# A change to a kernel

A Trainium2 kernel in raw Bass. Each change is traced through the code before it is run; then its result is given, and at the end why.

## The inputs

The reference program's inputs, by name, type and shape:

~~~text
x: float32 [8, 256, 128]
ctx_1024: float32 [8, 64, 128]
L0_attn_W_Q: float32 [16, 64, 128]
L0_attn_W_K: float32 [16, 64, 128]
L0_attn_W_V: float32 [16, 64, 128]
L0_attn_W_O: float32 [16, 128, 64]
L0_xattn_Wq: float32 [128, 128]
L0_xattn_bq: float32 [128]
L0_xattn_Wk: float32 [128, 128]
L0_xattn_bk: float32 [128]
L0_xattn_Wv: float32 [128, 128]
L0_xattn_bv: float32 [128]
L0_xattn_Wo: float32 [128, 128]
L0_xattn_bo: float32 [128]
L0_ffn_router_w: float32 [128, 14]
L0_ffn_rms_w: float32 [14, 128]
L0_ffn_w1: float32 [14, 128, 256]
L0_ffn_w2: float32 [14, 256, 128]
L0_ffn_rms_w_s: float32 [2, 128]
L0_ffn_w1_s: float32 [2, 128, 256]
L0_ffn_w2_s: float32 [2, 256, 128]
L1_attn_W_q: float32 [512, 128]
L1_attn_W_k: float32 [512, 128]
L1_attn_W_v: float32 [128, 128]
L1_attn_W_alpha_w: float32 [512, 128]
L1_attn_W_alpha_b: float32 [512]
L1_attn_W_o: float32 [128, 128]
L1_xattn_Wq: float32 [128, 128]
L1_ffn_router_w: float32 [64, 128]
L1_ffn_e_bias: float32 [64]
L1_ffn_Wg: float32 [64, 128, 64]
L1_ffn_Wu: float32 [64, 128, 64]
L1_ffn_Wd: float32 [64, 64, 128]
L1_ffn_SWg: float32 [128, 128]
L1_ffn_SWu: float32 [128, 128]
L1_ffn_SWd: float32 [128, 128]
~~~

## The kernel

This version passes the check below. Parts that the changes do not touch are left out, as marked.

~~~python
import math
from contextlib import ExitStack
import numpy as np
import concourse.bass as bass
from concourse import mybir
from concourse.alu_op_type import AluOpType as ALU
ACT = mybir.ActivationFunctionType
AX = mybir.AxisListType
F32 = mybir.dt.float32
F32R = mybir.dt.float32r
ds = bass.ds
B, S, D = 8, 256, 128
N = B * S
T = N // 128
SC = 64
CH = 512
NC_ = N // CH
H0, DH = 16, 64
PAIRS = H0 // 2
HX, DX = 16, 8
E0, E0R, HID = 16, 14, 256
H1 = 8
E1, I1, K1 = 64, 64, 8
LN_EPS, RMS_EPS, EPS = 1e-5, 1.1920929e-07, 1e-8
BIG = 1e30
def decoder_program(nc, a, out):
    CTX_PE = {"ck_ready": 1, "cv_ready": 2, "kn_ready": 3, "gt_ready": 4, "g2_ready": 5, "ke_ready": 6, "ve_ready": 7, "kk_ready": 8}
    CTX_ACT = {"ck_exp": 1, "cv_done": 2, "wq_hi": 3, "g2_done": 11, "ke_done": 12, "ve_done": 13, "kk_done": 14}
    CTX_DVE = {"ck_pos": 1, "ck_done": 2, "kn_sum": 3, "gbt_done": 4, "wq_lo": 5, "wr_split": 7}
    CTX_POOL = {"ck_neg": 1, "ck_sq": 2, "kn_done": 3}
    ctx = ExitStack()
    sems = {}
    def sem(name):
        if name not in sems:
            sems[name] = ctx.enter_context(nc.semaphore(name))
        return sems[name]
    def sb(name, shape, dt=F32, scope=ctx):
        return scope.enter_context(nc.sbuf_tensor(name, shape, dt))
    with ctx:
        PS = ctx.enter_context(nc.psum_tensor("PS", [128, 8 * CH], F32))
        def bank(n, w=CH, k=1):
            return PS[:, n * CH:n * CH + (k - 1) * CH + w]
        Xp = sb("Xp", [128, (B + 1) * S])
        X = Xp[:, S:].rearrange("p (t d) -> p t d", d=D)
# ... lines 45 to 51 left out
        scratch = sb("scratch", [128, 16])
# ... lines 53 to 73 left out
        wo1 = sb("wo1", [128, 128])
        wqe = sb("wqe", [128, 2, 128])
        BO = sb("BO", [128, 4, H1])
        KK = sb("KK", [128, B * SC])
# ... lines 78 to 86 left out
        wo1e = sb("wo1e", [128, 128])
# ... lines 88 to 95 left out
        VO = sb("VO", [128, 2, H0, 128], F32, sa)
        P = sb("P", [128, 4, 768], F32, sa)
        PT = sb("PT", [128, 2, 2, 384], F32, sa)
# ... lines 99 to 110 left out
        GBT = sb("GBT", [128, B, 128], F32, cx)
# ... lines 112 to 117 left out
        EQ = sb("EQ", [128, N], F32, sbs)
        RQ = sb("RQ", [128, N], F32, sbs)
        Q = sb("Q", [128, N], F32, sbs)
        SQ = sb("SQ", [128, N], F32, sbs)
        sbs.close()
        sc = ExitStack()
        XS = sb("XS", [128, T, 128], F32, sc)
        LT = sb("LT", [16, N], F32, sc)
# ... lines 126 to 130 left out
        RPL = sb("RPL", [128, T, 8], F32, sc)
        RP = sb("RP", [128, T, 20], F32, sc)
        GI = sb("GI", [128, T, 128], F32R, sc)
        SELT = sb("SELT", [128, N], F32R, sc)
# ... lines 135 to 139 left out
        SG = sb("SG", [128, 2, CH], F32, sc)
        Hf = sb("Hf", [128, 4, CH], F32, sc)
        HH = sb("HH", [128, 4, CH], F32R, sc)
        HL = sb("HL", [128, 4, CH], F32R, sc)
        OT = sb("OT", [128, N], F32, sc)
        sc.close()
        sd = ExitStack()
        VP = sb("VP", [128, N], F32, sd)
# ... lines 148 to 157 left out
        QS = sb("QS", [128, 2, CH], F32, sd1)
        PR = sb("PR", [128, 2, CH], F32, sd1)
        ZA = sb("ZA", [128, 2, CH], F32, sd1)
        ZR = sb("ZR", [128, 2, CH], F32, sd1)
        AB8 = sb("AB8", [H1, 2, N], F32, sd1)
        VS = sb("VS", [128, N], F32, sd1)
        sd1.close()
        R = H1 * S
        Wb = [sb(f"Wb{k}", [128, R], F32, sd) for k in range(2)]
        qb = sb("qb", [128, R], F32, sd)
        r0b = [sb(f"r0b{k}", [128, R], F32, sd) for k in range(2)]
        dfb = [sb(f"dfb{k}", [128, R], F32, sd) for k in range(2)]
        sgb = sb("sgb", [128, R], F32, sd)
        gb = [sb(f"gb{k}", [128, R], F32, sd) for k in range(2)]
        rb = sb("rb", [128, R], F32, sd)
        sd.close()
        se = ExitStack()
        XTf = sb("XTf", [128, N], F32, se)
        SE = sb("SE", [128, T, SC], F32, se)
        PE_T = sb("PE_T", [64, N], F32, se)
# ... lines 178 to 181 left out
        FL = sb("FL", [64, N], F32, sf)
        SCo = sb("SCo", [128, T, E1], F32, sf)
        SF = sb("SF", [128, T, E1], F32, sf)
# ... lines 185 to 192 left out
        GS = sb("GS", [128, T, 12], F32, sf)
        F8 = sb("F8", [128, T, 8], F32, sf)
        FR = sb("FR", [128, T, 8], F32, sf)
        GR = sb("GR", [128, T, 12], F32, sf)
        gm = sb("gm", [128, T, 8], F32, sf)
        FM = sb("FM", [128, T, E1], F32, sf)
        FRP = sb("FRP", [128, T, E1], F32, sf)
# ... lines 200 to 207 left out
        FG = sb("FG", [128, 2, CH], F32, sf)
        FU = sb("FU", [128, 2, CH], F32, sf)
        FH = sb("FH", [128, 4, CH], F32, sf)
        FHH = sb("FHH", [128, 4, CH], F32R, sf)
        FHL = sb("FHL", [128, 4, CH], F32R, sf)
        OT1 = sb("OT1", [128, N], F32, sf)
        sf.close()
        NEG = -3e38
        ab_dram = nc.dram_tensor("ab_dram", (2, H1, N), F32).ap()
        block = ctx.enter_context(nc.Block())
        def piece(q):
            r, h = q // 2, q % 2
            return (h * 128, 128) if r == 0 else (256 + h * 256, 256)
        def scores(par, q):
            r, h = q // 2, q % 2
            c = (2 * par + r) * CH + h * (128 if r == 0 else 256)
            return PS[:, c:c + (128 if r == 0 else 256)]
        PTP = bank(4, CH, 2).rearrange("p (a c) -> p a c", a=2)[:, :, 0:384]
        UB, OB = bank(6), bank(7)
        STEPS = 2 * PAIRS
        def ln_pool(pool, n):
            pool.wait_ge(sem("ln_mv"), T * (n + 1))
            pool.tensor_scalar(ms[:, :], mv[:, :, 1], LN_EPS, None, ALU.add).then_inc(sem("ln_ms"), 1)
            pool.wait_ge(sem("ln_ms"), n + 1)
            pool.tensor_tensor(rs[:, :], ms[:, :], neghalf[:, :], ALU.pow).then_inc(sem("ln_rs"), 1)
        def ln_vector(dve, n, src=None):
            src = src or (lambda t: X[:, t, :])
            for t in range(T):
                dve.bn_stats(st[:, t, :], src(t)).then_inc(sem("ln_st"), 1)
            for t in range(T):
                dve.wait_ge(sem("ln_st"), T * n + t + 1)
                dve.bn_aggr(mv[:, t, :], st[:, t, :]).then_inc(sem("ln_mv"), 1)
            dve.wait_ge(sem("ln_rs"), n + 1)
            for t in range(T):
                dve.tensor_scalar(X[:, t, :], src(t), mv[:, t, 0:1], rs[:, t:t + 1],
                                  ALU.subtract, ALU.mult).then_inc(sem("ln_x"), 1)
        def ln_lo(dve, n):
            with dve.Fori(0, NC_) as c:
                dve.wait_ge(sem("ln_hi"), NC_ * n + c + 1)
                dve.tensor_tensor(XTl[:, ds(c * CH, CH)], PS[:, ds(c * CH, CH)],
                                  XTh[:, ds(c * CH, CH)].bitcast(F32), ALU.subtract).then_inc(sem("ln_lo"), 1)
        def ln_tensor(pe, n, src=None, ready=None):
            for t in range(T):
                if ready:
                    pe.wait_ge(sem(ready), t + 1)
                else:
                    pe.wait_ge(sem("ln_x"), T * n + t + 1)
                r = pe.transpose(bank(t // 4)[:, t % 4 * 128:t % 4 * 128 + 128], (src or X)[:, t, :], ident[:, :])
                if t % 4 == 3:
                    r.then_inc(sem("ln_T"), 1)
        def ln_hi(act, n):
            with act.Fori(0, NC_) as c:
                act.wait_ge(sem("ln_T"), NC_ * n + c + 1)
                act.activation(XTh[:, ds(c * CH, CH)], PS[:, ds(c * CH, CH)], ACT.Copy).then_inc(sem("ln_hi"), 1)
        @block.sync
        def _(sp):
            sp.dma_start(ctxT[:, :], a["ctxT"]).then_inc(sem("ctx_in"), 16)
            sp.dma_start(wx[:, :, :], a["wx"]).then_inc(sem("ctx_in"), 16)
            sp.dma_start(brow[:, :], a["brow"]).then_inc(sem("ctx_in"), 16)
            sp.dma_start(bq[:, :], a["bq"]).then_inc(sem("ctx_in"), 16)
            for n in "qkvo":
                sp.dma_start(w64[n][:, :, :], a["w64" + n]).then_inc(sem("w64_in"), 16)
            sp.dma_start(xall[:, 0:N], a["xT"]).then_inc(sem("xT_in"), 16)
            sp.dma_start(X, a["x"]).then_inc(sem("x_in"), 16)
            sp.dma_start(wr_in[:, :], a["wr0"]).then_inc(sem("wr_in"), 16)
            for name, dst in (("wd", wd_in), ("abias", abias), ("wo1", wo1), ("wqe", wqe), ("wr1", wr1_in),
                              ("ebias", ebias), ("wsh", wsh)):
                sp.dma_start(dst[tuple([slice(None)] * len(dst.shape))], a[name]).then_inc(sem("l1_in"), 16)
            sp.wait_ge(sem("x_added"), NC_)
            sp.dma_start(rw[:, :], a["rw"]).then_inc(sem("rw_in"), 16)
            with sp.Fori(0, E0 // 2) as i:
                for s in range(2):
                    sp.wait_ge(sem("w_split"), i * 2 + s + 2)
                    sp.dma_start(W0[s][:, :], a["w12"][ds(i * 2 + s, 1), :, :].rearrange("o p n -> p (o n)")).then_inc(sem(f"w_in{s}"), 16)
            sp.wait_ge(sem("ab_done"), 2 * NC_)
            sp.dma_start(ab_dram.rearrange("n h t -> h n t"), AB8[:, :, :]).then_inc(sem("ab_out"), 16)
            sp.wait_ge(sem("ab_out"), 16)
            sp.dma_start(AB64[:, :, :], ab_dram.rearrange("n h (b t) -> (h b) n t", b=B)).then_inc(sem("ab_in"), 16)
            sp.wait_ge(sem("x_added"), 2 * NC_ + NC_)
            with sp.Fori(0, E1 // 4) as i:
                for s in range(2):
                    sp.wait_ge(sem("f_split"), i * 2 + s + 1)
                    sp.dma_start(W3[s][:, :], a["w3"][ds(i * 2 + s, 1), :, :].rearrange("o p n -> p (o n)")).then_inc(sem(f"w_in{s}"), 16)
            for c in range(NC_):
                sp.wait_ge(sem("ln_x"), 5 * T + 4 * c + 4)
                sp.dma_start(out[:, 4 * c:4 * c + 4, :], X[:, 4 * c:4 * c + 4, :]).then_inc(sem("out_done"), 16)
            sp.wait_ge(sem("out_done"), 16 * NC_)
        @block.gpsimd
        def _(pool):
# ... lines 297 to 323 left out
            def divide(g, k):
                slot, par = (k - 1) % 4, (k - 1) % 2
                pool.wait_ge(sem("rl_done"), g + 1)
                for r, w in ((0, 128), (1, 256)):
                    v = P[:, slot, 256 * r:256 * r + 2 * w].rearrange("p (h c) -> p h c", h=2)
                    f = rl[:, par, 2 * r:2 * r + 2].rearrange("p (h o) -> p h o", o=1).to_broadcast([128, 2, w])
                    last = pool.tensor_tensor(v, v, f, ALU.mult)
                last.then_inc(sem("norm_done"), 1)
# ... lines 332 to 342 left out
                pool.wait_ge(sem("q_elu"), c + 1)
                pool.tensor_tensor(SQ[:, cc], Q[:, cc], Q[:, cc], ALU.mult).then_inc(sem("q_sq"), 1)
            ln_pool(pool, 1)
            pool.wait_ge(sem("ln_rs"), 2)
            pool.tensor_tensor(ms[:, :], mv[:, :, 1], rs[:, :], ALU.mult).then_inc(sem("rms"), 1)
            pool.wait_ge(sem("rms"), 1)
            pool.tensor_tensor(ms[:, :], ms[:, :], rs[:, :], ALU.mult).then_inc(sem("rms"), 1)
# ... lines 350 to 367 left out
            with pool.Fori(0, E0 // 2) as i:
                for s in range(2):
# ... lines 370 to 375 left out
                    pool.tensor_tensor(W0h[s][:, :], W0[s][:, :], ones[:, 0:1].to_broadcast([128, 2 * HID]),
                                       ALU.mult).then_inc(sem("w_rounded"), 1)
                    pool.tensor_copy(esel[s][:, :], sel2[:, ds(e, 1)].to_broadcast([128, 128]).bitcast(F32R)).then_inc(sem("w_sel"), 1)
                    pool.wait_ge(sem("w_rounded"), e + 1)
                    pool.tensor_tensor(W0l[s][:, :], W0[s][:, :], W0h[s][:, :].bitcast(F32), ALU.subtract).then_inc(sem("w_split"), 1)
            ln_pool(pool, 2)
            for v in range(16):
                pool.wait_ge(sem("z_ln"), v + 1)
                pool.wait_ge(sem("z_pos"), v + 1)
                pool.tensor_tensor(ZR[:, v % 2, :], ZR[:, v % 2, :], ZA[:, v % 2, :], ALU.add).then_inc(sem("z_sp"), 1)
# ... lines 386 to 389 left out
            for k in range(2):
                pool.memset(gb[k][:, :], 0.0).then_inc(sem("floor_done"), 1)
            pool.memset(Wb[1][:, :], 0.0).then_inc(sem("w_copied"), 2)
            pool.memset(r0b[1][:, :], 0.0).then_inc(sem("signed_done"), 1)
            pool.wait_ge(sem("floor_done"), 2)
            def floor_terms(g, par):
                pool.wait_ge(sem("sgn_done"), g + 1)
                pool.wait_ge(sem("abs_done"), g + 1)
                pool.tensor_tensor(dfb[par][:, :], dfb[par][:, :], sgb[:, :], ALU.mult).then_inc(sem("signed_done"), 1)
                pool.wait_ge(sem("signed_done"), g + 2)
                pool.wait_ge(sem("scan2_done"), g + 1)
                later = lambda x: x[:, :].rearrange("p (h t) -> p h t", h=H1)[:, :, 1:]
                pool.tensor_tensor(later(gb[par]), later(dfb[par]), later(r0b[par]), ALU.add).then_inc(sem("floor_done"), 1)
            with pool.Fori(0, B // 2) as i:
                for k in range(2):
                    floor_terms(i * 2 + k, k)
            ln_pool(pool, 3)
            pool.wait_ge(sem("es_step"), 5 + 1)
            pool.tensor_tensor(SE[:, :, :], SE[:, :, :], el[:, :].rearrange("p (t o) -> p t o", o=1).to_broadcast([128, T, SC]),
                               ALU.mult).then_inc(sem("e_prob"), 1)
            ln_pool(pool, 4)
            pool.wait_ge(sem("x_added"), 2 * NC_ + NC_)
            pool.memset(GS[:, :, :], NEG).then_inc(sem("f_init"), 1)
            pool.memset(FR[:, :, :], NEG).then_inc(sem("f_init"), 1)
            pool.memset(FH[:, 3, :], 0.0).then_inc(sem("fh_done"), 1)
# ... lines 415 to 417 left out
            pool.memset(W3l[1][:, :].bitcast(F32), 0.0).then_inc(sem("f_init"), 1)
            pool.memset(scratch[:, 1:2], 0.0).then_inc(sem("fg_done"), 2)
            pool.memset(scratch[:, 2:3], 0.0).then_inc(sem("ft_done"), 2)
            pool.memset(scratch[:, 3:4], 0.0).then_inc(sem("fdown_done"), 8)
# ... lines 422 to 434 left out
        def _(act):
# ... lines 436 to 455 left out
            def split_x(b, slot):
                act.activation(xh[slot][:, :], xall[:, ds(b * S, S)] if not isinstance(b, int) else xall[:, b * S:b * S + S],
                               ACT.Copy).then_inc(sem("xh_done"), 1)
# ... lines 459 to 461 left out
            def exps(g, k):
                par, slot = (k - 1) % 2, (k - 1) % 4
                for q in range(4):
                    c, w = piece(q)
                    act.wait_ge(sem("masked"), g * 4 + q + 1)
                    last = act.activation(P[:, slot, c:c + w], P[:, slot, c:c + w], ACT.Exp, scale=-1.0,
                                          bias=mn[:, par, q:q + 1], accum_out=ls[:, par, q:q + 1])
                last.then_inc(sem("exp_done"), 1)
# ... lines 470 to 489 left out
                act.activation(EQ[:, c * CH:c * CH + CH], bank(4 + c), ACT.Ln, scale=float(DX)).then_inc(sem("q_ln"), 1)
                act.wait_ge(sem("q_ln"), c + 1)
                act.activation(EQ[:, c * CH:c * CH + CH], EQ[:, c * CH:c * CH + CH], ACT.Exp, scale=-0.5).then_inc(sem("q_inv"), 1)
            act.wait_ge(sem("rms"), 4)
            for t in range(T):
                act.wait_ge(sem("ln_x"), T + t + 1)
                act.activation(XS[:, t, :], X[:, t, :], ACT.Copy, scale=rs2[:, t:t + 1]).then_inc(sem("xs_done"), 1)
            ln_hi(act, 1)
# ... lines 498 to 505 left out
            def round_h(U, k):
                act.wait_ge(sem("h_done"), U + 2)
                act.activation(HH[:, (k - 1) % 4, :], Hf[:, (k - 1) % 4, :], ACT.Copy).then_inc(sem("hh_done"), 1)
            with act.Fori(0, E0 // 2) as i:
                for k in range(16):
                    U = i * 16 + k
# ... lines 512 to 517 left out
                act.wait_ge(sem("down_done"), E0 * 8 + 3 + 16)
                act.activation(OT[:, c * CH:c * CH + CH], bank(c), ACT.Copy).then_inc(sem("experts_out"), 1)
            ln_hi(act, 2)
            for v in range(16):
                j, p = v % 4, v % 2
                act.wait_ge(sem("dq_ready"), v + 1)
                if v >= 2:
# ... lines 525 to 543 left out
            def head_selector(b, slot):
                src = (sel2[:, ds(b, 64)] if not isinstance(b, int) else sel2[:, b:b + 64]).bitcast(F32)
                act.activation(dsel[slot][:, :, :], src.rearrange("p (h k) -> p h k", k=B)[:, :, 0:1].to_broadcast([128, H1, 128]),
                               ACT.Copy).then_inc(sem("dsel_done"), 1)
            head_selector(0, 0)
            act.wait_ge(sem("w_copied"), 2)
            with act.Fori(0, B // 2) as i:
                for k in range(2):
                    g = i * 2 + k
                    act.wait_ge(sem("scan2_done"), g + 1)
                    for r in range(4):
                        act.wait_ge(sem("w_bc"), g * 4 + r + 1)
                        act.activation(Wb[k][:, r * CH:r * CH + CH], bank(r % 2), ACT.Copy).then_inc(sem("w_copied"), 1)
                    act.wait_ge(sem("u_bc"), g * 4 + 1)
                    head_selector(g + 1, 1 - k)
                    act.wait_ge(sem("signed_done"), g + 1)
                    act.wait_ge(sem("scan1_done"), g + 1)
                    act.activation(sgb[:, :], r0b[k][:, :], ACT.Sign, bias=tiny[:, 0:1]).then_inc(sem("sgn_done"), 1)
                    act.wait_ge(sem("diff_done"), g + 1)
                    act.activation(dfb[k][:, :], dfb[k][:, :], ACT.Abs).then_inc(sem("abs_done"), 1)
            for c in range(NC_):
                act.wait_ge(sem("ln_T"), 3 * NC_ + c + 1)
                act.activation(XTf[:, c * CH:c * CH + CH], bank(c), ACT.Copy).then_inc(sem("ln_hi"), 1)
            act.wait_ge(sem("es_step"), 3 + 1)
            act.activation(SE[:, :, :], SE[:, :, :], ACT.Exp).then_inc(sem("e_exp"), 1)
            for c in range(NC_):
                act.wait_ge(sem("e_T"), c + 1)
                act.activation(PE_T[:, c * CH:c * CH + CH], bank(c)[0:64, :], ACT.Copy).then_inc(sem("e_pt"), 1)
            ln_hi(act, 4)
            for c in range(NC_):
                act.wait_ge(sem("router_T"), NC_ + c + 1)
                act.activation(FL[:, c * CH:c * CH + CH], bank(4 + c)[0:64, :], ACT.Copy).then_inc(sem("router_out"), 1)
            act.wait_ge(sem("logits_T"), 1 + 1)
# ... lines 577 to 587 left out
            def round_f(U, k):
                act.wait_ge(sem("fh_done"), U + 1)
                act.activation(FHH[:, (k - 1) % 4, :], FH[:, (k - 1) % 4, :], ACT.Copy).then_inc(sem("fhh_done"), 1)
            act.wait_ge(sem("sh_down"), NC_)
            with act.Fori(0, E1 // 4) as i:
                for k in range(8):
                    U = i * 8 + k
# ... lines 595 to 603 left out
        def _(dve):
# ... lines 605 to 651 left out
            def split_x(b, slot):
                dve.tensor_tensor(xl[slot][:, :], xall[:, ds(b * S, S)] if not isinstance(b, int) else xall[:, b * S:b * S + S],
                                  xh[slot][:, :].bitcast(F32), ALU.subtract).then_inc(sem("xl_done"), 1)
# ... lines 655 to 662 left out
            def mask_and_max(g, k):
                par, slot = (k - 1) % 2, (k - 1) % 4
                dve.wait_ge(sem("s_ready"), g + 1)
                dve.memset(scratch[:, 5:6], 0.0)
                for q in range(4):
                    c, w = piece(q)
                    dve.tensor_tensor_reduce(out=P[:, slot, c:c + w], in0=scores(par, q), in1=cmask[:, 256 - w:256],
                                             scale=1.0, scalar=3e38, op0=ALU.add, op1=ALU.min,
                                             accum_out=mn[:, par, q:q + 1]).then_inc(sem("masked"), 1)
            def invert(g, k):
                par = (k - 1) % 2
                dve.wait_ge(sem("exp_done"), g + 1)
                dve.reciprocal(rl[:, par, :], ls[:, par, :]).then_inc(sem("rl_done"), 1)
            def copy_pt(g, k):
                dve.wait_ge(sem("t_ready"), g + 1)
                dve.tensor_copy(PT[:, k % 2, :, :], PTP).then_inc(sem("pt_done"), 1)
            def add_out(b, g):
                dve.wait_ge(sem("pv_done"), g + 1)
                x = Xp[:, ds(b * S, S)] if not isinstance(b, int) else Xp[:, b * S:b * S + S]
                dve.tensor_tensor(x, x, OB[:, 0:256], ALU.add).then_inc(sem("acc_free"), 1)
# ... lines 683 to 695 left out
            G = B * PAIRS
# ... lines 697 to 721 left out
            dve.wait_ge(sem("x_added"), NC_)
            ln_vector(dve, 1)
            ln_lo(dve, 1)
            dve.wait_ge(sem("rms"), 4)
            dve.reciprocal(lm[:, :], rs2[:, :]).then_inc(sem("g_step"), 1)
            dve.wait_ge(sem("g_step"), 1)
            dve.wait_ge(sem("logits_T"), 1)
# ... lines 729 to 767 left out
            def rest_h(U, k):
                dve.wait_ge(sem("hh_done"), U + 1)
                dve.tensor_tensor(HL[:, (k - 1) % 4, :], Hf[:, (k - 1) % 4, :], HH[:, (k - 1) % 4, :].bitcast(F32),
                                  ALU.subtract).then_inc(sem("hl_done"), 1)
            with dve.Fori(0, E0 // 2) as i:
                for k in range(16):
                    U = i * 16 + k
# ... lines 775 to 780 left out
            dve.wait_ge(sem("experts_T"), NC_)
            ln_vector(dve, 2, lambda t: bank(4 + t // 4)[:, t % 4 * 128:t % 4 * 128 + 128])
            ln_lo(dve, 2)
            for v in range(16):
                j, p = v % 4, v % 2
                dve.wait_ge(sem("qs_done"), v + 1)
                dve.wait_ge(sem("dk_ready"), v + 1)
# ... lines 788 to 820 left out
            dve.tensor_tensor(WUr[64:128, :, :], wu[:, :, :], WUr[0:64, :, :].bitcast(F32), ALU.subtract).then_inc(sem("wu_done"), 1)
            dve.memset(scratch[:, 6:7], 0.0).then_inc(sem("qr_done"), 1)
            dve.memset(scratch[:, 7:8], 0.0).then_inc(sem("u_bc"), 1)
            dve.memset(scratch[:, 8:9], 0.0).then_inc(sem("scan2_done"), 1)
            dve.memset(scratch[:, 9:10], 0.0).then_inc(sem("y_done"), 1)
            def last_scan(g, par):
                dve.wait_ge(sem("floor_done"), g + 2)
                dve.wait_ge(sem("y_done"), g + 1)
                dve.tensor_tensor_scan(rb[:, :], Wb[1 - par][:, :], gb[1 - par][:, :], 0.0, ALU.mult, ALU.add).then_inc(sem("scan2_done"), 1)
            dve.wait_ge(sem("w_copied"), 2)
            dve.wait_ge(sem("signed_done"), 1)
            with dve.Fori(0, B // 2) as i:
                for k in range(2):
                    g = i * 2 + k
                    for r in range(4):
                        dve.wait_ge(sem("u_bc"), g * 4 + r + 2)
                        v = VP[:, ds(g * S, S)].rearrange("p (o t) -> p o t", o=1).to_broadcast([128, 2, S])
                        dve.tensor_tensor(qb[:, r * CH:r * CH + CH].rearrange("p (h t) -> p h t", h=2),
                                          bank(2).rearrange("p (h t) -> p h t", h=2), v, ALU.mult).then_inc(sem("qr_done"), 1)
                    dve.wait_ge(sem("qr_done"), g * 4 + 5)
                    dve.wait_ge(sem("w_copied"), g * 4 + 6)
                    dve.wait_ge(sem("y_done"), g + 1)
                    dve.wait_ge(sem("floor_done"), g + 1)
                    dve.tensor_tensor_scan(r0b[k][:, :], Wb[k][:, :], qb[:, :], 0.0, ALU.mult, ALU.add).then_inc(sem("scan1_done"), 1)
                    dve.wait_ge(sem("scan1_done"), g + 1)
                    dve.scalar_tensor_tensor(dfb[k][:, :], qb[:, :], -2.0, r0b[k][:, :], ALU.mult, ALU.add).then_inc(sem("diff_done"), 1)
                    last_scan(g, k)
            last_scan(B, 0)
            dve.wait_ge(sem("y_done"), B + 2)
            for c in range(NC_):
                x = Xp[:, S + c * CH:S + c * CH + CH]
                dve.tensor_tensor(x, x, bank(4 + c), ALU.add).then_inc(sem("x_added"), 1)
            dve.wait_ge(sem("x_added"), NC_ + NC_)
            ln_vector(dve, 3)
            dve.wait_ge(sem("es_ready"), 1)
            sc_ = bank(4, CH, 2).rearrange("p (b r s) -> p b r s", b=B, r=2)
            sev = SE[:, :, :].rearrange("p (b r) s -> p b r s", r=2)
            dve.tensor_tensor(sev[:, :, 0, :], sc_[:, :, 0, :], cmask[:, 128:192].rearrange("p (o s) -> p o s", o=1)
# ... lines 859 to 872 left out
            dve.wait_ge(sem("x_added"), 2 * NC_ + NC_)
            ln_vector(dve, 4)
            ln_lo(dve, 4)
            nf = [0]
            def link(ins):
                nf[0] += 1
                ins.then_inc(sem("f_step"), 1)
                dve.wait_ge(sem("f_step"), nf[0])
# ... lines 881 to 932 left out
            def rest_f(U, k):
                dve.wait_ge(sem("fhh_done"), U + 1)
                dve.tensor_tensor(FHL[:, (k - 1) % 4, :], FH[:, (k - 1) % 4, :], FHH[:, (k - 1) % 4, :].bitcast(F32),
                                  ALU.subtract).then_inc(sem("fhl_done"), 1)
            dve.wait_ge(sem("sh_hl"), NC_)
            dve.wait_ge(sem("sh_down"), NC_)
            with dve.Fori(0, E1 // 4) as i:
                for k in range(8):
                    U = i * 8 + k
# ... lines 942 to 952 left out
        def _(pe):
# ... lines 954 to 995 left out
            def mm3(dst, l, r, start=True, stop=True, skip=False):
                pe.matmul(dst, l[0], r[0], start=start, stop=False, skip_group_check=skip)
                pe.matmul(dst, l[0], r[1], start=False, stop=False, skip_group_check=skip)
                return pe.matmul(dst, l[1], r[0], start=False, stop=stop, skip_group_check=skip)
            def project_u(g, k):
                b, p = k // PAIRS, k % PAIRS
                for h in range(2):
                    w = slice((2 * p + h) * 128, (2 * p + h) * 128 + 128)
                    last = mm3(UB[:, h * S:h * S + S], (Mh[:, w], Ml[:, w]), (xh[b][:, :], xl[b][:, :]))
                last.then_inc(sem("u_ready"), 1)
            def transposes(g, k):
                slot = (k - 2) % 4
                pe.wait_ge(sem("norm_done"), g + 1)
                pe.wait_ge(sem("pt_done"), g + 1)
                for h in range(2):
                    for j, c in enumerate((h * 128, 256 + h * 256, 384 + h * 256)):
                        last = pe.transpose(bank(4 + h)[:, j * 128:j * 128 + 128], P[:, slot, c:c + 128], ident[:, :])
                last.then_inc(sem("t_ready"), 1)
            def weighted_sums(g, k, turn=None):
                p, par = (k - 3) % PAIRS, (k - 3) % 2
                pe.wait_ge(sem("pt_done"), g + 1)
                if p == 0:
                    pe.wait_ge(sem("acc_free"), turn * 2 + k // PAIRS + 2)
                for h in range(2):
                    for dst, blk, half in ((0, 0, 0), (128, 1, 0), (128, 2, 1)):
                        first = p == 0 and h == 0 and dst == 0
                        last = pe.matmul(OB[:, dst:dst + 128], PT[:, par, h, blk * 128:blk * 128 + 128],
                                         VO[:, half, 2 * p + h, :], start=first, stop=(p == PAIRS - 1 and h == 1),
                                         skip_group_check=True)
                last.then_inc(sem("pv_done"), 1)
# ... lines 1026 to 1057 left out
                pe.wait_ge(sem("ln_lo"), c + 1)
                mm3(bank(c), (wqh[:, :], wql[:, :]), (XTh[:, cc], XTl[:, cc])).then_inc(sem("q_ready"), 1)
            for c in range(NC_):
                pe.wait_ge(sem("q_sq"), c + 1)
                pe.matmul(bank(4 + c), blockones[:, :], SQ[:, c * CH:c * CH + CH], start=True, stop=True).then_inc(sem("q_norm"), 1)
            for c in range(NC_):
                pe.wait_ge(sem("q_done"), c + 1)
                for t in range(4 * c, 4 * c + 4):
                    dst = bank(c)[:, t % 4 * 128:t % 4 * 128 + 128]
                    pe.matmul(dst, Q[:, t * 128:t * 128 + 128], G2[:, t // 2, :], start=True, stop=False)
                    last = pe.matmul(dst, ones[0:1, :], brow[0:1, 256:384], start=False, stop=True)
                last.then_inc(sem("b_out"), 1)
            pe.wait_ge(sem("x_added"), NC_)
            ln_tensor(pe, 1, XS, "xs_done")
            pe.wait_ge(sem("ctx_dve"), CTX_DVE["wr_split"])
            for c in range(NC_):
                cc = slice(c * CH, c * CH + CH)
                pe.wait_ge(sem("ln_lo"), NC_ + c + 1)
                mm3(bank(4 + c), (wrh[:, :], wrl[:, :]), (XTh[:, cc], XTl[:, cc])).then_inc(sem("router_T"), 1)
            for t in range(T):
# ... lines 1078 to 1085 left out
            def residual(done):
                for t in range(T):
                    pe.matmul(bank(t // 4)[:, t % 4 * 128:t % 4 * 128 + 128], X[:, t, :], ident[:, :],
                              start=t % 4 == 0, stop=True, skip_group_check=True)
            residual(None)
            pe.wait_ge(sem("gates_out"), NC_)
            def down(U, k):
                s, c, n = (k - 3) // 8 % 2, (k - 3) // 2 % 4, (k - 3) % 2
                w = slice(HID + n * 128, HID + n * 128 + 128)
                pe.wait_ge(sem("hl_done"), U + 1)
                return mm3(bank(c), (W0h[s][:, w], W0l[s][:, w]), (HH[:, (k - 3) % 4, :], HL[:, (k - 3) % 4, :]),
                           start=False, skip=True).then_inc(sem("down_done"), 1)
            pe.wait_ge(sem("w2_zero"), 2)
            pe.wait_ge(sem("sel2_done"), 1)
            with pe.Fori(0, E0 // 2) as i:
                for k in range(16):
                    s, c, n = k // 8, k // 2 % 4, k % 2
                    cc = slice(c * CH, c * CH + CH)
                    U = i * 16 + k
# ... lines 1105 to 1118 left out
                if t % 4 == 3:
                    last.then_inc(sem("experts_T"), 1)
            ln_tensor(pe, 2)
            def head_sums(v):
                j, p = v % 4, v % 2
                pe.wait_ge(sem("pr_done"), v + 1)
                if j == 0 and v:
                    pe.wait_ge(sem("ab_done"), 2 * (v // 4))
                pe.matmul(bank(6)[0:H1, :], BO[:, j, :], PR[:, p, :], start=j == 0, stop=j == 3).then_inc(sem("b_sum"), 1)
                pe.wait_ge(sem("z_sp"), v + 1)
                last = pe.matmul(bank(7)[0:H1, :], BO[:, j, :], ZR[:, p, :], start=j == 0, stop=j == 3).then_inc(sem("a_sum"), 1)
            pe.wait_ge(sem("l1_split"), 3)
            pe.wait_ge(sem("bo_done"), 1)
# ... lines 1132 to 1135 left out
                    pe.wait_ge(sem("ln_lo"), 2 * NC_ + (c + 1) + (0 if c == 0 else 0))
                for n, what in enumerate(("dq_ready", "dk_ready", "dz_ready")):
                    if v == 0:
                        pe.wait_ge(sem("ln_lo"), 3 * NC_)
# ... lines 1140 to 1150 left out
                cc = slice(c * CH, c * CH + CH)
                w = slice(3 * CH, 3 * CH + 128)
                mm3(bank(c), (wdh[:, w], wdl[:, w]), (XTh[:, cc], XTl[:, cc])).then_inc(sem("dv_ready"), 1)
            def out_product(g, par):
                pe.wait_ge(sem("scan2_done"), g + 2)
                for t in range(2):
                    c0 = 3 * CH + S + g * S + t * 128
                    dst = PS[:, c0:c0 + 128] if isinstance(c0, int) else PS[:, ds(c0, 128)]
                    for h in range(H1):
                        tok = slice(h * S + t * 128, h * S + t * 128 + 128)
                        pe.matmul(dst, r0b[1 - par][:, tok], wo1[:, :], start=h == 0, stop=False)
                        last = pe.matmul(dst, rb[:, tok], wo1e[:, :], start=False, stop=h == H1 - 1)
                last.then_inc(sem("y_done"), 1)
            pe.wait_ge(sem("wu_done"), 1)
            pe.wait_ge(sem("vp_done"), 2 * NC_)
            pe.wait_ge(sem("ab_done"), 2 * NC_)
            pe.wait_ge(sem("y_done"), 1)
            with pe.Fori(0, B // 2) as i:
                for k in range(2):
                    g = i * 2 + k
# ... lines 1171 to 1176 left out
                        pe.wait_ge(sem("qr_done"), g * 4 + r + 1)
                        for h in range(2):
                            last = pe.matmul(bank(2)[:, h * S:h * S + S], dsel[k][:, 2 * r + h, :], WUr[:, 1, :], start=True, stop=True)
                        last.then_inc(sem("u_bc"), 1)
                    out_product(g, k)
            out_product(B, 0)
            ln_tensor(pe, 3)
            for t in range(T):
                pe.wait_ge(sem("ln_hi"), 3 * NC_ + t // 4 + 1)
                b = t // 2
                last = pe.matmul(bank(4 + t // 8)[:, t % 8 * SC:t % 8 * SC + SC], XTf[:, t * 128:t * 128 + 128], KK[:, b * SC:b * SC + SC],
# ... lines 1188 to 1198 left out
                if t % 4 == 3:
                    last.then_inc(sem("e_out"), 1)
            ln_tensor(pe, 4)
            for c in range(NC_):
                cc = slice(c * CH, c * CH + CH)
                pe.wait_ge(sem("ln_lo"), 3 * NC_ + c + 1)
                mm3(bank(4 + c), (wr1h[:, :], wr1l[:, :]), (XTh[:, cc], XTl[:, cc])).then_inc(sem("router_T"), 1)
            for t in range(T):
# ... lines 1207 to 1210 left out
            def shared_down(c):
                pe.wait_ge(sem("sh_hl"), c + 1)
                mm3(bank(c), (wshh[:, 256:384], wshl[:, 256:384]), (FHH[:, c % 2, :], FHL[:, c % 2, :]),
                    start=False, skip=True).then_inc(sem("sh_down"), 1)
# ... lines 1215 to 1232 left out
            def f_down(U, k):
                s, c = (k - 2) // 4 % 2, (k - 2) % 4
                pe.wait_ge(sem("fhl_done"), U + 1)
                mm3(bank(c), (W3h[s][:, 256:384], W3l[s][:, 256:384]), (FHH[:, (k - 2) % 4, :], FHL[:, (k - 2) % 4, :]),
                    start=False, skip=True).then_inc(sem("fdown_done"), 1)
            with pe.Fori(0, E1 // 4) as i:
                for k in range(8):
                    s, c = k // 4, k % 4
                    cc = slice(c * CH, c * CH + CH)
                    U = i * 8 + k
# ... lines 1243 to 1282 left out
def kernel(**inputs):
    import concourse.bacc as bacc
    from concourse.bass_utils import run_bass_kernel_spmd
    nc = bacc.Bacc("TRN2", target_bir_lowering=False, num_devices=1)
    arrays = host_layout({k: np.asarray(v) for k, v in inputs.items()})
    drams = {k: nc.dram_tensor("in_" + k, m.shape, mybir.dt.from_np(m.dtype), kind="ExternalInput").ap()
             for k, m in arrays.items()}
    out = nc.dram_tensor("out", (128, T, D), F32, kind="ExternalOutput").ap()
    decoder_program(nc, drams, out)
    got = run_bass_kernel_spmd(nc, [{"in_" + k: m for k, m in arrays.items()}], core_ids=[0])
    return got.results[0]["out"].transpose(1, 0, 2).reshape(B, S, D)
~~~

## The check

Each version is built for the chip and then run in the instruction-level simulator with its race detector on. The run must end, and the outputs must be finite and agree with the reference within bounds. A version can fail by a data race, a semaphore race, a deadlock, NaN or inf, wrong values, a read of memory that it has not written, or a refusal by the build. The simulator fills memory that was never written with NaN and refuses most reads of bytes that still belong to an earlier tile.

## Change 1, to the kernel above

~~~diff
--- before.py
+++ after.py
@@ -23,7 +23,7 @@
 E1, I1, K1 = 64, 64, 8
 LN_EPS, RMS_EPS, EPS = 1e-5, 1.1920929e-07, 1e-8
 BIG = 1e30
-def decoder_program(nc, a, out):
+def decoder_program(nc, a, out, stop=99):
     CTX_PE = {"ck_ready": 1, "cv_ready": 2, "kn_ready": 3, "gt_ready": 4, "g2_ready": 5, "ke_ready": 6, "ve_ready": 7, "kk_ready": 8}
     CTX_ACT = {"ck_exp": 1, "cv_done": 2, "wq_hi": 3, "g2_done": 11, "ke_done": 12, "ve_done": 13, "kk_done": 14}
     CTX_DVE = {"ck_pos": 1, "ck_done": 2, "kn_sum": 3, "gbt_done": 4, "wq_lo": 5, "wr_split": 7}
@@ -169,7 +169,7 @@
         dfb = [sb(f"dfb{k}", [128, R], F32, sd) for k in range(2)]
         sgb = sb("sgb", [128, R], F32, sd)
         gb = [sb(f"gb{k}", [128, R], F32, sd) for k in range(2)]
-        rb = sb("rb", [128, R], F32, sd)
+        rb = [sb(f"rb{k}", [128, R], F32, sd) for k in range(2)]
         sd.close()
         se = ExitStack()
         XTf = sb("XTf", [128, N], F32, se)
@@ -270,19 +270,32 @@
             sp.dma_start(xall[:, 0:N], a["xT"]).then_inc(sem("xT_in"), 16)
             sp.dma_start(X, a["x"]).then_inc(sem("x_in"), 16)
             sp.dma_start(wr_in[:, :], a["wr0"]).then_inc(sem("wr_in"), 16)
+            def stop_here(n):
+                sp.wait_ge(sem("ln_lo"), 4 * n)
+                sp.wait_ge(sem("ln_x"), 16 * n)
+                sp.dma_start(out, X).then_inc(sem("out_done"), 16)
+                sp.wait_ge(sem("out_done"), 16)
             for name, dst in (("wd", wd_in), ("abias", abias), ("wo1", wo1), ("wqe", wqe), ("wr1", wr1_in),
                               ("ebias", ebias), ("wsh", wsh)):
                 sp.dma_start(dst[tuple([slice(None)] * len(dst.shape))], a[name]).then_inc(sem("l1_in"), 16)
+            if stop <= 2:
+                return stop_here(stop)
             sp.wait_ge(sem("x_added"), NC_)
             sp.dma_start(rw[:, :], a["rw"]).then_inc(sem("rw_in"), 16)
             with sp.Fori(0, E0 // 2) as i:
                 for s in range(2):
                     sp.wait_ge(sem("w_split"), i * 2 + s + 2)
                     sp.dma_start(W0[s][:, :], a["w12"][ds(i * 2 + s, 1), :, :].rearrange("o p n -> p (o n)")).then_inc(sem(f"w_in{s}"), 16)
+            if stop <= 3:
+                return stop_here(stop)
             sp.wait_ge(sem("ab_done"), 2 * NC_)
             sp.dma_start(ab_dram.rearrange("n h t -> h n t"), AB8[:, :, :]).then_inc(sem("ab_out"), 16)
             sp.wait_ge(sem("ab_out"), 16)
             sp.dma_start(AB64[:, :, :], ab_dram.rearrange("n h (b t) -> (h b) n t", b=B)).then_inc(sem("ab_in"), 16)
+            if stop <= 4:
+                return stop_here(stop)
+            if stop <= 5:
+                return stop_here(stop)
             sp.wait_ge(sem("x_added"), 2 * NC_ + NC_)
             with sp.Fori(0, E1 // 4) as i:
                 for s in range(2):
@@ -343,6 +356,8 @@
                 pool.wait_ge(sem("q_elu"), c + 1)
                 pool.tensor_tensor(SQ[:, cc], Q[:, cc], Q[:, cc], ALU.mult).then_inc(sem("q_sq"), 1)
             ln_pool(pool, 1)
+            if stop <= 2:
+                return
             pool.wait_ge(sem("ln_rs"), 2)
             pool.tensor_tensor(ms[:, :], mv[:, :, 1], rs[:, :], ALU.mult).then_inc(sem("rms"), 1)
             pool.wait_ge(sem("rms"), 1)
@@ -379,6 +394,8 @@
                     pool.wait_ge(sem("w_rounded"), e + 1)
                     pool.tensor_tensor(W0l[s][:, :], W0[s][:, :], W0h[s][:, :].bitcast(F32), ALU.subtract).then_inc(sem("w_split"), 1)
             ln_pool(pool, 2)
+            if stop <= 3:
+                return
             for v in range(16):
                 pool.wait_ge(sem("z_ln"), v + 1)
                 pool.wait_ge(sem("z_pos"), v + 1)
@@ -391,6 +408,7 @@
                 pool.memset(gb[k][:, :], 0.0).then_inc(sem("floor_done"), 1)
             pool.memset(Wb[1][:, :], 0.0).then_inc(sem("w_copied"), 2)
             pool.memset(r0b[1][:, :], 0.0).then_inc(sem("signed_done"), 1)
+            pool.memset(rb[0][:, :], 0.0).then_inc(sem("scan2_done"), 1)
             pool.wait_ge(sem("floor_done"), 2)
             def floor_terms(g, par):
                 pool.wait_ge(sem("sgn_done"), g + 1)
@@ -404,10 +422,14 @@
                 for k in range(2):
                     floor_terms(i * 2 + k, k)
             ln_pool(pool, 3)
+            if stop <= 4:
+                return
             pool.wait_ge(sem("es_step"), 5 + 1)
             pool.tensor_tensor(SE[:, :, :], SE[:, :, :], el[:, :].rearrange("p (t o) -> p t o", o=1).to_broadcast([128, T, SC]),
                                ALU.mult).then_inc(sem("e_prob"), 1)
             ln_pool(pool, 4)
+            if stop <= 5:
+                return
             pool.wait_ge(sem("x_added"), 2 * NC_ + NC_)
             pool.memset(GS[:, :, :], NEG).then_inc(sem("f_init"), 1)
             pool.memset(FR[:, :, :], NEG).then_inc(sem("f_init"), 1)
@@ -490,6 +512,9 @@
                 act.activation(EQ[:, c * CH:c * CH + CH], bank(4 + c), ACT.Ln, scale=float(DX)).then_inc(sem("q_ln"), 1)
                 act.wait_ge(sem("q_ln"), c + 1)
                 act.activation(EQ[:, c * CH:c * CH + CH], EQ[:, c * CH:c * CH + CH], ACT.Exp, scale=-0.5).then_inc(sem("q_inv"), 1)
+            if stop <= 2:
+                ln_hi(act, 1)
+                return
             act.wait_ge(sem("rms"), 4)
             for t in range(T):
                 act.wait_ge(sem("ln_x"), T + t + 1)
@@ -518,6 +543,8 @@
                 act.wait_ge(sem("down_done"), E0 * 8 + 3 + 16)
                 act.activation(OT[:, c * CH:c * CH + CH], bank(c), ACT.Copy).then_inc(sem("experts_out"), 1)
             ln_hi(act, 2)
+            if stop <= 3:
+                return
             for v in range(16):
                 j, p = v % 4, v % 2
                 act.wait_ge(sem("dq_ready"), v + 1)
@@ -557,10 +584,13 @@
                     act.wait_ge(sem("u_bc"), g * 4 + 1)
                     head_selector(g + 1, 1 - k)
                     act.wait_ge(sem("signed_done"), g + 1)
-                    act.wait_ge(sem("scan1_done"), g + 1)
+                    act.wait_ge(sem("scan1_done"), g + 2)
                     act.activation(sgb[:, :], r0b[k][:, :], ACT.Sign, bias=tiny[:, 0:1]).then_inc(sem("sgn_done"), 1)
-                    act.wait_ge(sem("diff_done"), g + 1)
+                    act.wait_ge(sem("diff_done"), g + 2)
                     act.activation(dfb[k][:, :], dfb[k][:, :], ACT.Abs).then_inc(sem("abs_done"), 1)
+            if stop <= 4:
+                ln_hi(act, 3)
+                return
             for c in range(NC_):
                 act.wait_ge(sem("ln_T"), 3 * NC_ + c + 1)
                 act.activation(XTf[:, c * CH:c * CH + CH], bank(c), ACT.Copy).then_inc(sem("ln_hi"), 1)
@@ -570,6 +600,8 @@
                 act.wait_ge(sem("e_T"), c + 1)
                 act.activation(PE_T[:, c * CH:c * CH + CH], bank(c)[0:64, :], ACT.Copy).then_inc(sem("e_pt"), 1)
             ln_hi(act, 4)
+            if stop <= 5:
+                return
             for c in range(NC_):
                 act.wait_ge(sem("router_T"), NC_ + c + 1)
                 act.activation(FL[:, c * CH:c * CH + CH], bank(4 + c)[0:64, :], ACT.Copy).then_inc(sem("router_out"), 1)
@@ -722,6 +754,8 @@
             dve.wait_ge(sem("x_added"), NC_)
             ln_vector(dve, 1)
             ln_lo(dve, 1)
+            if stop <= 2:
+                return
             dve.wait_ge(sem("rms"), 4)
             dve.reciprocal(lm[:, :], rs2[:, :]).then_inc(sem("g_step"), 1)
             dve.wait_ge(sem("g_step"), 1)
@@ -781,6 +815,8 @@
             dve.wait_ge(sem("experts_T"), NC_)
             ln_vector(dve, 2, lambda t: bank(4 + t // 4)[:, t % 4 * 128:t % 4 * 128 + 128])
             ln_lo(dve, 2)
+            if stop <= 3:
+                return
             for v in range(16):
                 j, p = v % 4, v % 2
                 dve.wait_ge(sem("qs_done"), v + 1)
@@ -821,17 +857,20 @@
             dve.tensor_tensor(WUr[64:128, :, :], wu[:, :, :], WUr[0:64, :, :].bitcast(F32), ALU.subtract).then_inc(sem("wu_done"), 1)
             dve.memset(scratch[:, 6:7], 0.0).then_inc(sem("qr_done"), 1)
             dve.memset(scratch[:, 7:8], 0.0).then_inc(sem("u_bc"), 1)
-            dve.memset(scratch[:, 8:9], 0.0).then_inc(sem("scan2_done"), 1)
-            dve.memset(scratch[:, 9:10], 0.0).then_inc(sem("y_done"), 1)
+            dve.memset(bank(3), 0.0).then_inc(sem("scan1_done"), 1)
+            dve.memset(scratch[:, 10:11], 0.0).then_inc(sem("diff_done"), 1)
+            dve.memset(scratch[:, 8:9], 0.0).then_inc(sem("y0_done"), 1)
+            dve.memset(scratch[:, 9:10], 0.0).then_inc(sem("y1_done"), 1)
             def last_scan(g, par):
                 dve.wait_ge(sem("floor_done"), g + 2)
-                dve.wait_ge(sem("y_done"), g + 1)
-                dve.tensor_tensor_scan(rb[:, :], Wb[1 - par][:, :], gb[1 - par][:, :], 0.0, ALU.mult, ALU.add).then_inc(sem("scan2_done"), 1)
+                dve.wait_ge(sem("y1_done"), g + 1)
+                dve.tensor_tensor_scan(rb[1 - par][:, :], Wb[1 - par][:, :], gb[1 - par][:, :], 0.0, ALU.mult, ALU.add).then_inc(sem("scan2_done"), 1)
             dve.wait_ge(sem("w_copied"), 2)
             dve.wait_ge(sem("signed_done"), 1)
             with dve.Fori(0, B // 2) as i:
                 for k in range(2):
                     g = i * 2 + k
+                    dve.wait_ge(sem("diff_done"), g + 1)
                     for r in range(4):
                         dve.wait_ge(sem("u_bc"), g * 4 + r + 2)
                         v = VP[:, ds(g * S, S)].rearrange("p (o t) -> p o t", o=1).to_broadcast([128, 2, S])
@@ -839,19 +878,21 @@
                                           bank(2).rearrange("p (h t) -> p h t", h=2), v, ALU.mult).then_inc(sem("qr_done"), 1)
                     dve.wait_ge(sem("qr_done"), g * 4 + 5)
                     dve.wait_ge(sem("w_copied"), g * 4 + 6)
-                    dve.wait_ge(sem("y_done"), g + 1)
+                    dve.wait_ge(sem("y0_done"), g + 1)
                     dve.wait_ge(sem("floor_done"), g + 1)
                     dve.tensor_tensor_scan(r0b[k][:, :], Wb[k][:, :], qb[:, :], 0.0, ALU.mult, ALU.add).then_inc(sem("scan1_done"), 1)
-                    dve.wait_ge(sem("scan1_done"), g + 1)
+                    dve.wait_ge(sem("scan1_done"), g + 2)
                     dve.scalar_tensor_tensor(dfb[k][:, :], qb[:, :], -2.0, r0b[k][:, :], ALU.mult, ALU.add).then_inc(sem("diff_done"), 1)
                     last_scan(g, k)
             last_scan(B, 0)
-            dve.wait_ge(sem("y_done"), B + 2)
+            dve.wait_ge(sem("y1_done"), B + 3)
             for c in range(NC_):
                 x = Xp[:, S + c * CH:S + c * CH + CH]
                 dve.tensor_tensor(x, x, bank(4 + c), ALU.add).then_inc(sem("x_added"), 1)
             dve.wait_ge(sem("x_added"), NC_ + NC_)
             ln_vector(dve, 3)
+            if stop <= 4:
+                return ln_lo(dve, 3)
             dve.wait_ge(sem("es_ready"), 1)
             sc_ = bank(4, CH, 2).rearrange("p (b r s) -> p b r s", b=B, r=2)
             sev = SE[:, :, :].rearrange("p (b r) s -> p b r s", r=2)
@@ -873,6 +914,8 @@
             dve.wait_ge(sem("x_added"), 2 * NC_ + NC_)
             ln_vector(dve, 4)
             ln_lo(dve, 4)
+            if stop <= 5:
+                return
             nf = [0]
             def link(ins):
                 nf[0] += 1
@@ -1067,6 +1110,8 @@
                     pe.matmul(dst, Q[:, t * 128:t * 128 + 128], G2[:, t // 2, :], start=True, stop=False)
                     last = pe.matmul(dst, ones[0:1, :], brow[0:1, 256:384], start=False, stop=True)
                 last.then_inc(sem("b_out"), 1)
+            if stop <= 2:
+                return ln_tensor(pe, 1)
             pe.wait_ge(sem("x_added"), NC_)
             ln_tensor(pe, 1, XS, "xs_done")
             pe.wait_ge(sem("ctx_dve"), CTX_DVE["wr_split"])
@@ -1119,6 +1164,8 @@
                 if t % 4 == 3:
                     last.then_inc(sem("experts_T"), 1)
             ln_tensor(pe, 2)
+            if stop <= 3:
+                return
             def head_sums(v):
                 j, p = v % 4, v % 2
                 pe.wait_ge(sem("pr_done"), v + 1)
@@ -1151,20 +1198,22 @@
                 cc = slice(c * CH, c * CH + CH)
                 w = slice(3 * CH, 3 * CH + 128)
                 mm3(bank(c), (wdh[:, w], wdl[:, w]), (XTh[:, cc], XTl[:, cc])).then_inc(sem("dv_ready"), 1)
-            def out_product(g, par):
-                pe.wait_ge(sem("scan2_done"), g + 2)
+            def product(g, col, src, w, done, first=False):
                 for t in range(2):
-                    c0 = 3 * CH + S + g * S + t * 128
-                    dst = PS[:, c0:c0 + 128] if isinstance(c0, int) else PS[:, ds(c0, 128)]
+                    dst = PS[:, ds(g * S + col + t * 128, 128)] if not isinstance(g, int) else PS[:, g * S + col + t * 128:g * S + col + t * 128 + 128]
                     for h in range(H1):
-                        tok = slice(h * S + t * 128, h * S + t * 128 + 128)
-                        pe.matmul(dst, r0b[1 - par][:, tok], wo1[:, :], start=h == 0, stop=False)
-                        last = pe.matmul(dst, rb[:, tok], wo1e[:, :], start=False, stop=h == H1 - 1)
-                last.then_inc(sem("y_done"), 1)
+                        last = pe.matmul(dst, src[:, h * S + t * 128:h * S + t * 128 + 128], w[:, :],
+                                         start=first and t == 0 and h == 0, stop=h == H1 - 1, skip_group_check=True)
+                last.then_inc(sem(done), 1)
+            def states_product(g, par):
+                pe.wait_ge(sem("scan1_done"), g + 1)
+                product(g, 3 * CH + S, r0b[1 - par], wo1, "y0_done", first=par == 1)
+            def floors_product(g, par):
+                pe.wait_ge(sem("scan2_done"), g + 1)
+                product(g, 3 * CH, rb[par], wo1e, "y1_done")
             pe.wait_ge(sem("wu_done"), 1)
             pe.wait_ge(sem("vp_done"), 2 * NC_)
             pe.wait_ge(sem("ab_done"), 2 * NC_)
-            pe.wait_ge(sem("y_done"), 1)
             with pe.Fori(0, B // 2) as i:
                 for k in range(2):
                     g = i * 2 + k
@@ -1178,9 +1227,14 @@
                         for h in range(2):
                             last = pe.matmul(bank(2)[:, h * S:h * S + S], dsel[k][:, 2 * r + h, :], WUr[:, 1, :], start=True, stop=True)
                         last.then_inc(sem("u_bc"), 1)
-                    out_product(g, k)
-            out_product(B, 0)
+                    states_product(g, k)
+                    floors_product(g, k)
+            states_product(B, 0)
+            floors_product(B, 0)
+            floors_product(B + 1, 1)
             ln_tensor(pe, 3)
+            if stop <= 4:
+                return
             for t in range(T):
                 pe.wait_ge(sem("ln_hi"), 3 * NC_ + t // 4 + 1)
                 b = t // 2
@@ -1199,6 +1253,8 @@
                 if t % 4 == 3:
                     last.then_inc(sem("e_out"), 1)
             ln_tensor(pe, 4)
+            if stop <= 5:
+                return
             for c in range(NC_):
                 cc = slice(c * CH, c * CH + CH)
                 pe.wait_ge(sem("ln_lo"), 3 * NC_ + c + 1)
~~~

### Trace

1. The diff, in order.
- `stop=99` is added, with early returns for `stop <= 2..5` on every queue.
- `rb` becomes two buffers of [128, 2048] F32.
- Pool: `memset(rb[0])` increments `scan2_done`.
- ACT: waits on `scan1_done` and `diff_done` move from g+1 to g+2.
- DVE: the scratch seed of `scan2_done` goes. `memset(bank(3))` seeds `scan1_done`, and scratch column 10 seeds `diff_done`. `y_done` splits into `y0_done` and `y1_done`.
- DVE: `last_scan` writes `rb[1 - par]`. A `diff_done` wait precedes the products. The final wait is `y1_done` B+3.
- PE: `out_product` splits into `states_product` (r0b, wo1) and `floors_product` (rb, wo1e, one block later). The `y_done` ≥ 1 wait is removed. The tail calls are states(8), floors(8), floors(9).

2. `stop`. `decoder_program(nc, drams, out)` leaves it at 99, so every `if stop <= n` is false and no return is taken. `stop_here` is defined but never called. These hunks emit nothing.

3. Space. R is 2048, so the second `rb` adds 8 KiB per partition in scope `sd`. The printed R-sized buffers go from 11 to 12, 88 to 96 KiB. The declarations around them are partly left out, so the total cannot be formed. The later scope `se` reuses the region. Its first writers follow `ln_x` of pass 3, which follows `y1_done`; that count is checked in step 6.

4. Which block sits in which `rb`? `last_scan(g, par)` treats block g-1 and writes `rb[1-par]`.
- g=0: Wb[1] and gb[1] are zero, so rb[1] becomes zero.
- g=1: rb[0] gets block 0. g=2: rb[1] gets block 1. `last_scan(8, 0)`: rb[1] gets block 7.
- `floors_product(g, par)` waits `scan2_done` ≥ g+1, which is Pool's seed plus scans 0..g-1. Scan g-1 has the other parity and wrote `rb[par]`, block g-2.
- Column 1536+256g equals 2048+256(g-2). g=2 gives 2048, g=5 gives 2816, g=9 gives 3840 (block 7). g=0 and g=1 put zeros into bank 3.
The total of `scan2_done` is 1+9=10, and floors(9) waits 10. The indices agree.

5. Could the scan of g=0 meet `scan2_done` ≥ 1 in place of Pool's memset? DVE waits `w_copied` ≥ 6 before scan 0. Pool gives 2; ACT gives the other 4 only after `act.wait_ge(sem("scan2_done"), g + 1)`, which is ≥ 1. Scan 0 therefore follows the Pool memset. It closes there.

6. Reuse of `rb`. `last_scan(g)` overwrites what floors(g-1) read. `y1_done` ≥ g+1 is the seed plus floors 0..g-1: g=0 needs 1, g=4 needs 5, g=8 needs 9. The final total is 1+10=11=B+3, as waited. The last `y0_done` matmuls stand before floors(9) on PE, and the Trainium skill (TensorE page) says that MATMULs complete in program order, so `y1_done` 11 covers them.

7. `r0b`. `states_product(g, par)` reads `r0b[1-par]`, block g-1, after `scan1_done` ≥ g+1, i.e. the seed plus scans 0..g-1. Scan g overwrites `r0b[k]`, read by states(g-1); `y0_done` ≥ g+1 covers that. Its Pool reader is floor_terms(g-2), and `floor_done` ≥ g+1 is 2+(g-1). For g=0, is `r0b[1]` zeroed before PE reads it? The seed of `scan1_done` does not say so. PE, however, has passed `qr_done` ≥ 4, whose DVE products follow `dve.wait_ge(sem("signed_done"), 1)`. Closed.

8. Shifted counts. Scan g brings `scan1_done` to g+2, and both DVE and ACT wait g+2. The difference brings `diff_done` to g+2, as ACT waits. At the top of trip g, DVE waits `diff_done` ≥ g+1, so the reader of `qb` in trip g-1 has finished. `dfb[k]` is free through `floor_done`. `Wb[k]` is free through `scan2_done` ≥ g+1, which includes last_scan(g-1).

9. PSUM flags. Start is set only for states at odd g, t=0, h=0: g=1 is column 2048 (bank 4), g=3 bank 5, g=5 bank 6, g=7 bank 7. The PSUM page says that this clears bits over the whole bank. Nothing of the new sum is in that bank yet: floors(g) of the same trip comes after, in an earlier bank. The t=1 half and the next even block (g=2, column 2304) find clear bits, overwrite at h=0 and add afterwards. floors(2) adds at 2048 and floors(3) at 2304, after their states. states(3) clears bank 5 only. No partial sum is lost. `stop=True` followed by `start=False` with `skip_group_check=True` is the form of `down` and `f_down`, and the page gives `last_mm` no observable effect.

10. Bank 3. states(0), floors(0) and floors(1) add zero products to it. Bits there are set by the `dv_ready` matmuls, so the adds land on the DVE zeros. F32 is a legal DVE write to PSUM. PE touches the bank after `scan1_done` ≥ 1, the memset itself. Are earlier readers done when DVE overwrites it? They signal through `vp_done`, whose lines are left out; it cannot be settled for an ACT reader. Nothing printed reads bank 3 before `ln_tensor(pe, 3)` overwrites it.

11. The removed `pe.wait_ge(sem("y_done"), 1)`. It had put PE after every DVE seed. For `y0_done` and `y1_done`, PE's first increment follows `qr_done` ≥ 4, later than both seeds on DVE. For `u_bc`, PE's r=0 increment needs only `qr_done` ≥ 1, the seed before `u_bc`'s own. So the DVE seed and PE's first increment lack a printed order. DVE's first wait is for 2, reachable only with both: PE's second `u_bc` needs `qr_done` ≥ 2, a product after that wait. ACT's `u_bc` ≥ 1 comes after `w_bc` ≥ 4. If the partly left-out r loop issues `w_bc` beside `u_bc`, PE has by then passed `qr_done` ≥ 3, hence both increments. No wait is released early on that reading. What the detector makes of two unordered increments is a residual risk.

12. Liveness. states(g) needs scan g-1; floors(g) needs last_scan(g-1), which needs floor_terms(g-2) and floors(g-2). PE's `u_bc` of trip g needs DVE work of earlier trips and the products just before. floor_terms(g) needs last_scan(g-1). Every arrow points to earlier work, and the tail follows the same pattern. No cycle.

13. Weighing. Indices, counts, buffer reuse and written bits all close. The riskiest new access is the DVE overwrite of `rb[1 - par]` beside PE's floors reads; `dve.wait_ge(sem("y1_done"), g + 1)` closes it. What stays open is the `u_bc` seed order, the unseen readers of bank 3 and 8 KiB of unseen space. The forecast is a pass, with a semaphore race as the likeliest alternative.

Verdict before the run: it passes the check (chance of passing: 70 in 100).

### Result

The version passed the check.

## Why change 1 passed

A near version failed with a data race:

~~~text
RaceCondition: Single-core race (core 0)
WRITE(qb) without proper synchronization with prior op READ(qb) which is DVE instruction #1372, but this WRITE is only synchronized with DVE instructions through #1371.
Prior Instruction I-2696 : DVE TensorScalarPtr wait:S[scan1_done]>=R[DVE_tmp_2693] out=[dt.float32@dfb0_set:[[2048, 128], [1, 2048]]] in=[dt.float32@qb_set:[[2048, 128], [1, 2048]], -2, dt.float32@r0b0_set:[[2048, 128], [1, 2048]]] op0=AluOpType.mult reverse0=False op1=AluOpType.add reverse1=False apply_transpose=False is_tensor_scalar_addr=False is_scalar_tensor_tensor=True is_tensor_tensor_scan=False negate_second_output=False  update:S[diff_done]++1
[cut]
~~~

From that version to this one:

~~~diff
--- before.py
+++ after.py
@@ -587,5 +587,5 @@
                     act.wait_ge(sem("scan1_done"), g + 2)
                     act.activation(sgb[:, :], r0b[k][:, :], ACT.Sign, bias=tiny[:, 0:1]).then_inc(sem("sgn_done"), 1)
-                    act.wait_ge(sem("diff_done"), g + 1)
+                    act.wait_ge(sem("diff_done"), g + 2)
                     act.activation(dfb[k][:, :], dfb[k][:, :], ACT.Abs).then_inc(sem("abs_done"), 1)
             if stop <= 4:
@@ -859,4 +859,5 @@
             dve.memset(scratch[:, 7:8], 0.0).then_inc(sem("u_bc"), 1)
             dve.memset(bank(3), 0.0).then_inc(sem("scan1_done"), 1)
+            dve.memset(scratch[:, 10:11], 0.0).then_inc(sem("diff_done"), 1)
             dve.memset(scratch[:, 8:9], 0.0).then_inc(sem("y0_done"), 1)
             dve.memset(scratch[:, 9:10], 0.0).then_inc(sem("y1_done"), 1)
@@ -870,4 +871,5 @@
                 for k in range(2):
                     g = i * 2 + k
+                    dve.wait_ge(sem("diff_done"), g + 1)
                     for r in range(4):
                         dve.wait_ge(sem("u_bc"), g * 4 + r + 2)
~~~

The easiest place to break was the single `qb`. In trip g, `scalar_tensor_tensor(dfb[k]..., qb...)` reads it, and the first `qr_done` product of trip g+1 overwrites it, both on DVE.

In the old kernel `out_product(g, k)` waited `scan2_done` ≥ g+2: the seed plus scans 0..g. So `last_scan(g)`, issued after the difference, had finished before PE's next `u_bc`, on which the next product waits.

The split lowers PE's `scan2_done` wait to g+1 and adds a `scan1_done` wait for g+1, each a seed plus scans 0..g-1. The next `u_bc` therefore no longer carries trip g's difference.

The near version shows the gap. The message names the difference as #1372 (output `dfb0_set`, so k = 0), with the write synchronized only through #1371. That is likely the preceding `r0b` scan, covered by the `scan1_done` wait before the difference. The writer's text is cut; it is likely the first product of the k = 1 trip.

The new line `dve.wait_ge(sem("diff_done"), g + 1)` counts the seed plus differences 0..g-1. The scratch seed lets trip 0 through, and ACT's wait becomes g+2 to match.

The deciding rule, that a DVE write needs a synchronization covering an earlier DVE read of the same bytes, comes from the message. The VectorE page measures same-engine read-after-write, not this write-after-read; harm on a chip was not run.

The trace in hindsight. The forecast was right. Step 8 decided it: it took `diff_done` ≥ g+1 as the seed plus the differences of earlier trips, and closed the `qb` reuse. Step 13 named the `rb` overwrite as the riskiest access; the near version broke at `qb`, already covered in step 8. Step 10 rested on left-out lines for bank 3's earlier readers, step 11 on the partly left-out r loop, and step 3 could not form the space total. The pass settles these for the build and the checker: the space fits, and no race was reported on bank 3 or on the `u_bc` seed order.

To carry over. When a product is moved one block later and its semaphore wait drops by one, check which same-engine buffer reuse the old higher count also covered, here the read of single-buffered `qb`, and find the line that now orders it.
